# A change to a kernel

A Trainium2 kernel in raw Bass. Each change is traced through the code before it is run; then its result is given, and at the end why.

## The inputs

From the reference program:

~~~python
kernel_name = 'mk_xattn_ffn_d1_seqx_r4_265f0b'
~~~

The reference program's inputs, by name, type and shape:

~~~text
x: float32 [8, 112, 512]
ctx_512: float32 [8, 375, 128]
L0_xattn_Wq: float32 [512, 512]
L0_xattn_Wkv_expand: float32 [1024, 128]
L0_xattn_Wout: float32 [512, 512]
L0_ffn_gate_weight: float32 [8, 512]
L0_ffn_gate_up_weights: float32 [8, 704, 512]
L0_ffn_down_weights: float32 [8, 512, 352]
L0_ffn_shared_gate_up: float32 [1408, 512]
L0_ffn_shared_down: float32 [512, 704]
~~~

## The kernel

This version passes the check below. Parts that the changes do not touch are left out, as marked.

~~~python
import numpy as np
import concourse.bass as bass
from concourse import mybir
from concourse.alu_op_type import AluOpType as ALU
ACT = mybir.ActivationFunctionType
F32 = mybir.dt.float32
U32 = mybir.dt.uint32
I32 = mybir.dt.int32
F32R = mybir.dt.float32r
AX = mybir.AxisListType
P = 128
LN_EPS = 1e-5
MASKED = -3.0e38
class SbufMap:
# ... lines 15 to 21 left out
    def tensor(self, name, shape, dtype=F32):
        return self.inside([self.region(4 * int(np.prod(shape[1:]))), None], name, shape, dtype)
    def inside(self, cursor, name, shape, dtype=F32):
        nbytes = -(-4 * int(np.prod(shape[1:])) // 32) * 32
        t = self.nc.alloc_sbuf_tensor_at(name, shape, dtype, offset=cursor[0])
        cursor[0] += nbytes
        assert cursor[1] is None or cursor[0] <= cursor[1], name
        return t
def build(nc, x, ctxT, wqT, wkvT, woT, gateT, guT, dnT, sguT, sdnT, out):
    NB, SQ, H = x.shape
    L = ctxT.shape[0]
    C = H // P
    HD = 32
    NH = H // HD
    R = P // HD
    E = guT.shape[0]
    F = dnT.shape[1]
    FS = sdnT.shape[0]
    T = NB * SQ
    TOPK = 2
    NT = (TOPK * T + E * (P - 1)) // P
    FK = [(k, min(P, F - k)) for k in range(0, F, P)]
    FSK = [(k, min(P, FS - k)) for k in range(0, FS, P)]
    NJ = len(FSK)
# ... lines 46 to 48 left out
    GU, DN = C * 2 * F, len(FK) * H
    w_exp_at = m.region(4 * E * (GU + DN))
    w_gu = nc.alloc_sbuf_tensor_at("w_gu", [P, E * GU], F32, offset=w_exp_at)
    w_dn = nc.alloc_sbuf_tensor_at("w_dn", [P, E * DN], F32, offset=w_exp_at + 4 * E * GU)
    shared_at = m.region(4 * 2 * (C * 2 * F + len(FK) * H))
    shared_end = m.at
    xres = m.tensor("xres", [SQ, NB, H])
    x2T_at = m.region(4 * C * T)
    ident = m.tensor("ident", [P, P])
    small = [m.at, nc.sbuf_usable_end]
    def loaded_and_split(cursor, name, shape):
        at = cursor[0]
        raw = m.inside(cursor, name, shape)
        lo = nc.alloc_sbuf_tensor_at(name + "_lo", shape, F32R, offset=at)
        return raw, (m.inside(cursor, name + "_hi", shape, F32R), lo)
    w_gate, w_gate2 = loaded_and_split(small, "w_gate", [P, C, E])
    BLK = 4
    NBLK = NB // BLK
    W = BLK * SQ
# ... lines 68 to 78 left out
    lgT = m.inside(small, "lgT", [E, T])
    att = [w_exp_at, shared_at]
    wq_at = att[1] - 2 * 4 * C * H
    w_q, w_q2 = loaded_and_split([wq_at, att[1]], "w_q", [P, C, H])
    w_kv, w_kv2 = loaded_and_split(att, "w_kv", [P, 2 * H])
    w_o, w_o2 = loaded_and_split(att, "w_o", [P, C, H])
    ctx, ctx2 = loaded_and_split(att, "ctx", [P, NB, SQ])
    mask = m.inside(att, "mask", [SQ, C, SQ])
    xn = [m.inside(att, f"xn{i}", [SQ, H]) for i in range(2)]
    xnT = []
    for k, cursor in enumerate((att, [x2T_at, x2T_at + 4 * C * T])):
        xnT.append(tuple(m.inside(cursor, f"xnT{k}_{part}", [P, C, W], F32R) for part in ("hi", "lo")))
    qT = [m.inside(att, f"qT{i}", [P, C, W]) for i in range(NBLK)]
    kT = [m.inside(att, f"kT{i}", [P, C, W]) for i in range(NBLK)]
    v_sb = m.inside(att, "v_sb", [SQ, H])
    score_at = [sg_end, shared_end - 2 * 4 * 2 * H]
    score = [m.inside(score_at, f"score{r}", [SQ, C, SQ]) for r in range(R)]
    prob = [m.inside(att, f"prob{r}", [SQ, C, SQ]) for r in range(R)]
    probT = [m.inside(att, f"probT{r}", [SQ, C, SQ]) for r in range(R)]
    oT = tuple(nc.alloc_sbuf_tensor_at(f"oT_{part}", [P, C, SQ], F32R, offset=at)
               for part, at in (("hi", act0_at), ("lo", act0_at + 4 * W)))
    x2T = (nc.alloc_sbuf_tensor_at("x2T_hi", [P, C, T], F32R, offset=x2T_at),
           nc.alloc_sbuf_tensor_at("x2T_lo", [P, C, T], F32R, offset=wq_at))
    keep = [att[0], wq_at]
    keep_from = keep[0]
    XW = H + 8
    x2n = m.inside(keep, "x2n", [SQ, NB, XW])
    token = x2n[:, :, H:H + 1].bitcast(I32)
    weight = x2n[:, :, H + 1]
    dn_end = [w_exp_at + 4 * (E * GU + (e + 1) * DN) for e in range(E)]
    n_early = sum(end <= keep_from for end in dn_end)
    n_late = sum(end > wq_at for end in dn_end)
    loop = [x2T_at, x2T_at + 4 * C * T]
# ... lines 112 to 123 stand in the diff
    negmax = sb("negmax", [SQ, R, C])
    rowsum = sb("rowsum", [SQ, R, C])
    rrow = sb("rrow", [SQ, R, C])
    bn1, mv1, var1, rstd1 = (sb(n, [SQ, NB, k]) for n, k in (("bn1", 6), ("mv1", 2), ("var1", 1), ("rstd1", 1)))
    bn2, mv2, var2, rstd2 = (sb(n, [SQ, NB, k]) for n, k in (("bn2", 6), ("mv2", 2), ("var2", 1), ("rstd2", 1)))
    minus_half = sb("minus_half", [SQ, 1])
    sb = lambda name, shape, dtype=F32: m.inside(keep, name, shape, dtype)
    tri = sb("tri", [SQ, SQ])
    ones = sb("ones", [SQ, P])
    down8 = sb("down8", [SQ, NB, E])
    below = sb("below", [P, E, E])
    thresh = sb("thresh", [P, E, T // P])
    tile_no = sb("tile_no", [1, NT, E])
    rt = lambda name: sb(name, [SQ, NB, E])
    logit, pexp, prb, eq, cand, oh1, oh2, prb2 = (rt(n) for n in "logit pexp prb eq cand oh1 oh2 prb2".split())
    rv = lambda name: sb(name, [SQ, NB])
    lmax, lsum, lrec, first1, first2 = (rv(n) for n in "lmax lsum lrec first1 first2".split())
    picked = sb("picked", [SQ, NB + 1, E])
    before = sb("before", [SQ, NB + 1, E])
    count = sb("count", [P, E])
    overs = sb("over", [P, E, T // P])
    tiles = sb("tiles", [P, E])
    tilesb = sb("tilesb", [P, E, E])
    base = sb("base", [P, E])
    rank = rt("rank")
    slot = rt("slot")
    slot1 = rt("slot1")
    slot2 = rt("slot2")
# ... lines 152 to 168 stand in the diff
        "ctx_hi ctx_lo wkv_hi wkv_lo wkv_lo2 wq_hi wq_lo wq_lo2 wo_hi wo_lo wg_hi wg_lo wsg_hi wsg_lo wsd_hi wsd_lo "
# ... lines 170 to 182 stand in the diff
            def load_ctx(k):
                at = slice(k * BLK, (k + 1) * BLK)
                sp.dma_start(ctx[:, at, :], ctxT[:, at, 0:SQ]).then_inc(s[f"ctx{k}"], 16)
            load_ctx(0)
            sp.dma_start(xres[:, 0, :], x[0]).then_inc(s["x0"], 16)
            sp.dma_start(w_kv[:, :], wkvT).then_inc(s["wkv"], 16)
            sp.dma_start(xres[:, 1:BLK, :], x[1:BLK].rearrange("b q d -> q b d")).then_inc(s["x0b"], 16)
            sp.dma_start(w_q[:, :, :], wqT.rearrange("(c p) d -> p c d", p=P)).then_inc(s["wq"], 16)
            sp.dma_start(xres[:, BLK:NB, :], x[BLK:NB].rearrange("b q d -> q b d")).then_inc(s["xrest"], 16)
            load_ctx(1)
            sp.dma_start(w_o[:, :, :], woT.rearrange("(c p) d -> p c d", p=P)).then_inc(s["wo"], 16)
            sp.dma_start(w_gate[:, :, :], gateT).then_inc(s["wgate"], 16)
            def load_sg(j):
                k, w = FSK[j]
                for n in range(2):
                    sp.dma_start(w_sg[j % 2][:, :, n * w:(n + 1) * w], sguT[:, :, n * FS + k:n * FS + k + w])\
                        .then_inc(s[f"wsg{j % 2}"], 16)
            def load_sd(j):
                k, w = FSK[j]
                sp.dma_start(w_sd[j % 2][0:w, :], sdnT[k:k + w, :]).then_inc(s[f"wsd{j % 2}"], 16)
            for j in range(2):
                load_sg(j)
                load_sd(j)
# ... lines 206 to 212 stand in the diff
                k2 = F // P * P
                at = w_dn[:, e * DN:(e + 1) * DN].rearrange("p (k d) -> p k d", d=H)
                sp.dma_start(at[:, 0:k2 // P, :],
                             dnT[e, 0:k2, :].rearrange("(k p) d -> p k d", p=P)).then_inc(sem, 16)
                sp.dma_start(at[0:F - k2, k2 // P, :], dnT[e, k2:F, :]).then_inc(sem, 16)
            sp.wait_ge(s["op"], NB)
            def next_sg(j):
                sp.wait_ge(s["sg"], NBLK * (j - 1))
                load_sg(j)
            def next_sd(j):
                sp.wait_ge(s["sdn"], NB * (j - 1))
                load_sd(j)
            def load_x(i):
                sp.dma_start(xs_in[:, 0:H], xs_dram[bass.ds(i * P, P), 0:H]).then_inc(s["xin"], 16)
            for e in range(0, 2):
                load_gu(e, s["we"])
            next_sg(2)
            for e in range(2, 5):
                load_gu(e, s["we"])
            next_sg(3)
            next_sd(2)
            for e in range(5, E):
                load_gu(e, s["we"])
            for e in range(n_early):
                load_dn(e, s["we"])
            next_sg(4)
# ... lines 239 to 245 stand in the diff
            load_x(0)
            for e in range(n_early, E - n_late):
                load_dn(e, s["we"])
            next_sd(5)
            sp.dma_start(dest[:, :, :], xs_dram[:, H:H + 2].bitcast(U32).rearrange("(n p) o -> p n o", p=P),
                         allow_slow_non_contiguous=True).then_inc(s["dest"], 16)
            sp.wait_ge(s["sg"], NBLK * NJ)
            for e in range(E - n_late, E):
                load_dn(e, s["we_late"])
# ... lines 255 to 261 stand in the diff
            start_sum(NB - 1, NB)
            sp.wait_ge(s["Tx"], 2)
            load_x(2)
            sp.wait_ge(s["sres"], NB * NJ)
            start_sum(NB - BLK, NB - 1)
            with sp.Fori(3, NT) as i:
# ... lines 268 to 276 stand in the diff
            def own(ins):
                cnt[0] += 1
                ins.then_inc(s["sel"], 1)
                pool.wait_ge(s["sel"], cnt[0])
            own(pool.memset(ident[:, :], 0.0))
            pool.affine_select(out=ident[:, :], in_=ident[:, :], compare_op=ALU.not_equal, fill=1.0, base=0,
                               pattern=[[-1, P]], channel_multiplier=1).then_inc(s["const"], 1)
            pool.memset(minus_half[:, :], -0.5).then_inc(s["const"], 1)
            pool.memset(no_row[:, :], 0.0).then_inc(s["zt"], 1)
            pool.wait_ge(s["zt"], 1)
            pool.iota(no_row[:, H:H + 1].bitcast(I32), [[0, 1]], base=T, channel_multiplier=1).then_inc(s["zt"], 1)
            own(pool.memset(mask[:, :, :], 0.0))
# ... lines 289 to 291 left out
            def normalised(b):
                r = R - 1
                pool.wait_ge(s["rr"], R * (b + 1))
                pool.tensor_tensor(prob[r][:, :, :], prob[r][:, :, :],
                                   rrow[:, r, :].unsqueeze(2).to_broadcast([SQ, C, SQ]), ALU.mult)\
                    .then_inc(s["prob3"], 1)
            def rstd(n, stats, var, rs, mv, own_sem, done):
                pool.wait_ge(s[stats], n + 1)
                pool.tensor_scalar(var[:, n, :], mv[:, n, 1:2], LN_EPS, 1.0, ALU.add, ALU.mult).then_inc(s[own_sem], 1)
# ... lines 301 to 304 left out
            pool.tensor_tensor(w_kv2[1][:, H:2 * H], w_kv[:, H:2 * H], w_kv2[0][:, H:2 * H].bitcast(F32), ALU.subtract)\
# ... lines 306 to 328 left out
            own(pool.iota(thresh[:, :, :], [[0, E], [P, T // P]], base=0, channel_multiplier=0,
# ... lines 330 to 333 left out
            own(pool.memset(x2n[:, :, H:XW], 0.0))
            pool.iota(token, [[SQ, NB], [0, 1]], base=0, channel_multiplier=1).then_inc(s["tok"], 1)
# ... lines 336 to 341 left out
                rstd(n, "st2", var2, rstd2, mv2, "rs2a", "rs2b")
            pool.wait_ge(s["zero"], 16)
            pool.wait_ge(s["x2n"], NB)
            pool.wait_ge(s["pos"], 2)
            pool.wait_ge(s["tok"], 1)
            def scatter(k, sem):
                for b in range(NB):
                    pool.indirect_dma_start(
                        out=xs_dram[:, :], out_offset=bass.IndirectOffsetOnAxis(ap=slot_i[:, k, b:b + 1], axis=0),
                        in_=x2n[:, b, :], in_offset=None).then_inc(s[sem], 16)
            scatter(0, "scat1")
            pool.wait_ge(s["scat1"], 16 * NB)
# ... lines 354 to 410 stand in the diff
                for c in range(C):
                    ins = pe.transpose(dst[:, c * SQ:(c + 1) * SQ], src[:, c * P:(c + 1) * P], ident[0:SQ, 0:SQ])
                return ins
            def product(dst, terms, start=True, stop=True, first=0, last=None):
                passes = [(a[i], b[j]) for a, b in terms for i, j in ((1, 0), (0, 1), (0, 0))]
                for n, (a, b) in list(enumerate(passes))[first:last]:
                    ins = pe.matmul(dst, a, b, start=start and n == 0, stop=stop and n == len(passes) - 1)
                return ins
            def both(pair, *at):
                return tuple(t[at] for t in pair)
            every = slice(None)
            def t1(n, bank_):
                pe.wait_ge(s["xn"], n + 1)
                transposes(bank_, xn[n % 2]).then_inc(s["T1"], 1)
            def q_proj(k, j, bank_):
                product(bank_[:, 0:W], [(both(w_q2, every, c, slice(j * P, (j + 1) * P)), both(xnT[k], every, c, every))
                                        for c in range(C)]).then_inc(s["Q"], 1)
            def k_proj(k, j, bank_):
                product(bank_[:, 0:W], [(both(w_kv2, every, slice(j * P, (j + 1) * P)),
                                         both(ctx2, every, slice(k * BLK, (k + 1) * BLK), every))]).then_inc(s["K"], 1)
            def v_proj(n):
                product(A[0:SQ, :], [(both(ctx2, every, n, every), both(w_kv2, every, slice(H, 2 * H)))])\
                    .then_inc(s["V"], 1)
            def out_proj(n, first, last):
                pe.wait_ge(s["oT_hi"], n + 1)
                pe.wait_ge(s["oT_lo"], n + 1)
                ins = product(D[0:SQ, :], [(both(oT, every, c, every), both(w_o2, every, c, every))
                                           for c in range(C)], first=first, last=last)
                if last == 3 * C:
                    ins.then_inc(s["op"], 1)
            def t2(n):
                pe.wait_ge(s["x2n"], n + 1)
                for c in range(C):
                    ins = pe.transpose(B[:, c * SQ:(c + 1) * SQ], x2n[:, n, c * P:(c + 1) * P], ident[0:SQ, 0:SQ])
                ins.then_inc(s["T2"], 1)
            def scores(b):
# ... lines 447 to 450 left out
                for r, c in sorted(order) if b == 0 else order:
                    rows = slice(HD * r, HD * (r + 1))
                    ins = pe.matmul(S[r][0:SQ, c * SQ:(c + 1) * SQ], qT[k][rows, c, cols], kT[k][rows, c, cols],
                                    start=True, stop=True)
                    if c == C - 1:
                        ins.then_inc(s["S"], 1)
            def shared_gu(j, t, halves=(0, 1)):
# ... lines 458 to 466 left out
                for h in halves[0:-(-2 * w // P)]:
                    ins = product(dst[h][:, 0:W], [(both(w_sg2[j % 2], every, c, slice(h * P, (h + 1) * P)),
                                                    both(x2T, every, c, cols)) for c in range(C)])
                if halves[-1] == 1:
                    ins.then_inc(s["sg"], 1)
# ... lines 472 to 486 left out
            for what, value in (("wq_hi", 2), ("wq_lo", 1), ("wq_lo2", 1), ("xnT_hi", BLK), ("xnT_lo", BLK)):
                pe.wait_ge(s[what], value)
# ... lines 489 to 514 left out
            for b in range(NB):
# ... lines 516 to 527 left out
                for r in range(R):
# ... lines 529 to 551 left out
                    for c in range(C):
                        ins = pe.transpose((A, B)[r % 2][0:SQ, c * SQ:(c + 1) * SQ], prob[r][:, c, :],
                                           ident[0:SQ, 0:SQ])
                    ins.then_inc(s["PT"], 1)
# ... lines 556 to 558 left out
                for h in range(NH):
# ... lines 560 to 562 left out
                    ins = pe.matmul(CC[HD * r:HD * (r + 1), c * SQ:(c + 1) * SQ], v_sb[:, h * HD:(h + 1) * HD],
                                    probT[r][:, c, :], start=True, stop=True)
                ins.then_inc(s["O"], 1)
# ... lines 566 to 571 left out
            def t_x(i):
                pe.wait_ge(s["xin"], 16 * i + 16)
                for c in range(C):
                    ins = pe.transpose(S[2][:, c * P:(c + 1) * P], xs_in[:, c * P:(c + 1) * P], ident[:, :])
                ins.then_inc(s["Tx"], 1)
            out_bank = (B, CC, D, A)
            def shared_down(j, t):
# ... lines 579 to 583 left out
                for i in range(BLK):
                    n = NB * j + t * BLK + i
                    if n >= BLK:
                        pe.wait_ge(s["sres"], n - BLK + 1)
                    if n == BLK - 1:
                        pe.wait_ge(s["rt"], 1)
                    if n == NB + BLK - 1:
                        pe.wait_ge(s["rk"], 2)
                    product(out_bank[i][0:SQ, :], [(both(act_s2[t], slice(0, w), slice(i * SQ, (i + 1) * SQ)),
                                                    both(w_sd2[j % 2], slice(0, w), every))]).then_inc(s["sdn"], 1)
            def logits(t):
                product((CC, D)[t][0:E, 0:W], [(both(w_gate2, every, c, every), both(x2T, every, c, slice(t * W, (t + 1) * W)))
                                               for c in range(C)]).then_inc(s["lgT"], 1)
# ... lines 597 to 610 left out
            pe.wait_ge(s["lgs"], NBLK)
            for b in range(NB):
                ins = pe.transpose(A[0:SQ, b * E:(b + 1) * E], lgT[:, b * SQ:(b + 1) * SQ], ident[0:E, 0:E])
            ins.then_inc(s["lg"], 1)
# ... lines 615 to 618 left out
            pe.wait_ge(s["trip"], 1)
            pe.wait_ge(s["sres"], NB)
            pe.matmul(A[0:SQ, 0:NB * E], tri[:, :], picked[:, 0:NB, :], start=True, stop=False)
            pe.matmul(A[0:SQ, 0:NB * E], ones[:, 0:SQ], before[:, 0:NB, :], start=False, stop=True).then_inc(s["rank"], 1)
            pe.matmul(A[:, NB * E:(NB + 1) * E], ones[:, :], before[:, NB, :], start=True, stop=True)\
                .then_inc(s["rank"], 1)
# ... lines 625 to 627 left out
            for j in range(3, NJ):
# ... lines 629 to 632 left out
            shared_down(NJ - 1, 0)
            pe.wait_ge(s["sact"], NBLK * NJ)
            t_x(0)
            shared_down(NJ - 1, 1)
            def gate_up(i):
                pe.wait_ge(s["xs_hi"], i + 1)
                pe.wait_ge(s["xs_lo"], i + 1)
                for c in range(C):
                    pe.wait_ge(s["gu_hi"], C * i + c + 1)
                    pe.wait_ge(s["gu_lo"], C * i + c + 1)
                    for n, (x_, w_) in enumerate(((0, 1), (0, 0), (1, 0))):
                        for dst, f0 in ((S[0], 0), (S[1], F)):
# ... lines 645 to 690 stand in the diff
                act.activation(dst, src, ACT.Copy).then_inc(s[sem], 1)
            def as_chunks(b, w=SQ, p=P):
                return b[0:p, 0:C * w].rearrange("p (c q) -> p c q", c=C)
            def hi(dst, src, sem):
                copy_out(dst, src, sem)
            def put_xnT(n, bank_):
                act.wait_ge(s["T1"], n + 1)
                at = n % BLK * SQ
                hi(xnT[n // BLK][0][:, :, at:at + SQ], as_chunks(bank_), "xnT_hi")
            def put_qT(k, j, bank_):
                act.wait_ge(s["Q"], C * k + j + 1)
                copy_out(qT[k][:, j, :], bank_[:, 0:W], "QT")
# ... lines 703 to 705 left out
            def put_v(n):
                act.wait_ge(s["V"], n + 1)
                copy_out(v_sb[:, :], A[0:SQ, :], "Vs")
            def put_x2T(n):
                act.wait_ge(s["T2"], n + 1)
                hi(x2T[0][:, :, n * SQ:(n + 1) * SQ], as_chunks(B), "x2T_hi")
            def sg_hi(j):
                act.wait_ge(s[f"wsg{j % 2}"], 32 * (j // 2 + 1))
                w2 = 2 * FSK[j][1]
                hi(w_sg2[j % 2][0][:, :, 0:w2], w_sg[j % 2][:, :, 0:w2], "wsg_hi")
            def sd_hi(j):
                act.wait_ge(s[f"wsd{j % 2}"], 16 * (j // 2 + 1))
                w = FSK[j][1]
                hi(w_sd2[j % 2][0][0:w, :], w_sd[j % 2][0:w, :], "wsd_hi")
            def exps(b, r):
# ... lines 721 to 723 left out
                for c in range(C):
                    ins = act.activation(prob[r][:, c, :], score[r][:, c, :], ACT.Exp, bias=negmax[:, r, c:c + 1],
                                         accum_out=rowsum[:, r, c:c + 1])
                ins.then_inc(s["exp"], 1)
# ... lines 728 to 788 left out
            def shared_silu(j, t):
                w = FSK[j][1]
                act.wait_ge(s["sg"], NBLK * j + t + 1)
                act.activation(silu_s[t][0:w, :], S[2 * t][0:w, 0:W], ACT.Silu).then_inc(s["ssil"], 1)
            def shared_hi(j, t):
                w = FSK[j][1]
                n = NBLK * j + t
                if j >= 1:
                    act.wait_ge(s["sdn"], NB * (j - 1) + BLK * (t + 1))
                act.wait_ge(s["sact"], n + 1)
                hi(act_s2[t][0][0:w, :], act_s[t][0:w, :], "sact_hi")
            def put_logits(t):
                act.wait_ge(s["lgT"], t + 1)
                copy_out(lgT[:, t * W:(t + 1) * W], (CC, D)[t][0:E, 0:W], "lgs")
# ... lines 803 to 812 left out
            act.wait_ge(s["rt"], 1)
            act.activation(pexp[:, :, :], logit[:, :, :], ACT.Exp).then_inc(s["lexp"], 1)
# ... lines 815 to 818 left out
            sd_hi(2)
            for j in range(2, NJ):
                shared_silu(j, 0)
                shared_hi(j, 0)
                shared_silu(j, 1)
                shared_hi(j, 1)
                if j + 2 < NJ:
                    sg_hi(j + 2)
                if j + 1 < NJ:
                    sd_hi(j + 1)
            def xs_hi(i):
# ... lines 830 to 893 stand in the diff
                dve.bn_stats(bn[:, n, :], xres[:, n, :]).then_inc(s[own_sem], 1)
                dve.wait_ge(s[own_sem], n + 1)
                dve.bn_aggr(mv[:, n, :], bn[:, n, :]).then_inc(s[done], 1)
            def apply(n, dst, mv, rs, ready, done):
                dve.wait_ge(s[ready], n + 1)
                dve.tensor_scalar(dst, xres[:, n, :], mv[:, n, 0:1], rs[:, n, :],
                                  ALU.subtract, ALU.mult).then_inc(s[done], 1)
            def lo(parts, src, hi_sem, value, sem, at):
                dve.wait_ge(s[hi_sem], value)
                hi_, lo_ = (t[at] for t in parts)
                dve.tensor_tensor(lo_, src, hi_.bitcast(F32), ALU.subtract).then_inc(s[sem], 1)
# ... lines 905 to 912 left out
            def xnT_lo(n, bank_):
                at = n % BLK * SQ
                lo(xnT[n // BLK], as_chunks(bank_), "xnT_hi", n + 1, "xnT_lo", (slice(None), slice(None), slice(at, at + SQ)))
            def add_attention(n):
                dve.wait_ge(s["op"], n + 1)
                dve.tensor_tensor(xres[:, n, :], xres[:, n, :], D[0:SQ, :], ALU.add).then_inc(s["x1"], 1)
                dve.wait_ge(s["x1"], n + 1)
                stats(n, bn2, mv2, "bs2", "st2")
            def apply2(n):
                apply(n, x2n[:, n, 0:H], mv2, rstd2, "rs2b", "x2n")
            def x2T_lo(n):
                lo(x2T, as_chunks(B), "x2T_hi", n + 1, "x2T_lo", (slice(None), slice(None), slice(n * SQ, (n + 1) * SQ)))
# ... lines 925 to 930 left out
            def masked(b, r):
                dve.wait_ge(s["S"], R * b + r + 1)
                dve.scalar_tensor_tensor(out=score[r][:, :, :].rearrange("p c k -> p (c k)"),
                                         in0=S[r][0:SQ, 0:C * SQ], scalar=SCALE,
                                         in1=mask[:, :, :].rearrange("p c k -> p (c k)"),
                                         op0=ALU.mult, op1=ALU.add).then_inc(s["ms"], 1)
# ... lines 937 to 948 left out
            whole = slice(None)
# ... lines 950 to 1017 left out
            def shared_act(j, t):
# ... lines 1019 to 1021 left out
                if j >= 1:
                    dve.wait_ge(s["sdn"], NB * (j - 1) + BLK * (t + 1))
                up = S[2 * t + 1][0:w, 0:W] if 2 * w > P else S[2 * t][w:2 * w, 0:W]
                dve.tensor_tensor(act_s[t][0:w, :], up, silu_s[t][0:w, :], ALU.mult).then_inc(s["sact"], 1)
                lo(act_s2[t], act_s[t][0:w, :], "sact_hi", n + 1, "sact_lo", (slice(0, w), whole))
            def add_shared(j, t, banks=range(BLK)):
                for i in banks:
                    b = t * BLK + i
                    dve.wait_ge(s["sdn"], NB * j + b + 1)
                    dve.tensor_tensor(xres[:, b, :], xres[:, b, :], (B, CC, D, A)[i][0:SQ, :], ALU.add)\
                       .then_inc(s["sres"], 1)
            cnt = [0]
            def link(ins):
                cnt[0] += 1
                ins.then_inc(s["rtc"], 1)
                dve.wait_ge(s["rtc"], cnt[0])
# ... lines 1038 to 1049 left out
            dve.wait_ge(s["lg"], 1)
            dve.wait_ge(s["const"], 4)
            dve.wait_ge(s["tok"], 1)
            lg = A[0:SQ, 0:NB * E].rearrange("p (b e) -> p b e", e=E)
            link(dve.tensor_reduce(lmax[:, :], lg, AX.X, ALU.max))
            dve.tensor_tensor(logit[:, :, :], lg, over_e(lmax[:, :]), ALU.subtract).then_inc(s["rt"], 1)
            dve.wait_ge(s["lexp"], 1)
# ... lines 1057 to 1063 left out
            link(dve.tensor_tensor(picked[:, 0:NB, :], oh1[:, :, :], oh2[:, :, :], ALU.add))
            for b in range(NB):
                last = dve.tensor_tensor(before[:, b + 1, :], before[:, b, :], picked[:, b, :], ALU.add)
                if b < NB - 1:
                    link(last)
            last.then_inc(s["trip"], 1)
            add_shared(0, 0)
            shared_act(1, 0)
            add_shared(0, 1)
# ... lines 1073 to 1075 left out
            dve.wait_ge(s["rank"], 2)
            dve.tensor_copy(rank[:, :, :], A[0:SQ, 0:NB * E].rearrange("p (b e) -> p b e", e=E)).then_inc(s["rk"], 1)
            dve.tensor_copy(count[:, :], A[:, NB * E:(NB + 1) * E]).then_inc(s["rk"], 1)
            dve.wait_ge(s["rk"], 2)
            link(dve.tensor_tensor(overs[:, :, :], count[:, :].unsqueeze(2).to_broadcast([P, E, T // P]),
                                   thresh[:, :, :], ALU.is_gt))
            link(dve.tensor_reduce(tiles[:, :], overs[:, :, :], AX.X, ALU.add))
            link(dve.tensor_tensor(tilesb[:, :, :], tiles[:, :].unsqueeze(1).to_broadcast([P, E, E]),
                                   below[:, :, :], ALU.mult))
            link(dve.tensor_reduce(base[:, :], tilesb[:, :, :], AX.X, ALU.add))
            link(dve.scalar_tensor_tensor(out=slot[:, :, :], in0=base[0:SQ, :].unsqueeze(1).to_broadcast([SQ, NB, E]),
                                          scalar=float(P), in1=rank[:, :, :],
                                          op0=ALU.mult, op1=ALU.add))
            link(dve.tensor_tensor(slot1[:, :, :], slot[:, :, :], oh1[:, :, :], ALU.mult))
            link(dve.tensor_tensor(slot2[:, :, :], slot[:, :, :], oh2[:, :, :], ALU.mult))
            with nc.allow_low_precision(reason="slots are whole numbers under 2^24, exact in both types"):
                dve.tensor_reduce(slot_i[:, 0, :], slot1[:, :, :], AX.X, ALU.add).then_inc(s["pos"], 1)
                dve.tensor_reduce(slot_i[:, 1, :], slot2[:, :, :], AX.X, ALU.add).then_inc(s["pos"], 1)
# ... lines 1094 to 1102 stand in the diff
                    add_shared(j - 1, t)
                    shared_act(j, t)
                if j + 2 < NJ:
                    sg_lo(j + 2)
                if j + 1 < NJ:
                    sd_lo(j + 1)
            add_shared(NJ - 1, 0)
# ... lines 1110 to 1158 stand in the diff
    from concourse.bass_utils import run_bass_kernel_spmd
    def by_rows(w):
        t = np.swapaxes(np.asarray(w), -1, -2)
        t = t.reshape(*t.shape[:-2], t.shape[-2] // P, P, t.shape[-1])
        return np.swapaxes(t, -3, -2)
    arrays = {
        "x": x,
        "ctxT": np.asarray(ctx_512).transpose(2, 0, 1),
        "wqT": np.asarray(L0_xattn_Wq).T,
        "wkvT": np.asarray(L0_xattn_Wkv_expand).T,
        "woT": np.asarray(L0_xattn_Wout).T,
        "gateT": by_rows(L0_ffn_gate_weight),
        "guT": by_rows(L0_ffn_gate_up_weights),
        "dnT": np.swapaxes(np.asarray(L0_ffn_down_weights), 1, 2),
        "sguT": by_rows(L0_ffn_shared_gate_up),
        "sdnT": np.asarray(L0_ffn_shared_down).T,
    }
# ... lines 1176 to 1182 stand in the diff
~~~

## The check

Each version is built for the chip and then run in the instruction-level simulator with its race detector on. The run must end, and the outputs must be finite and agree with the reference within bounds. A version can fail by a data race, a semaphore race, a deadlock, NaN or inf, wrong values, a read of memory that it has not written, or a refusal by the build. The simulator fills memory that was never written with NaN and refuses most reads of bytes that still belong to an earlier tile.

## Change 1, to the kernel above

~~~diff
--- before.py
+++ after.py
@@ -112,12 +112,13 @@
     pair = lambda cursor, name, shape: tuple(m.inside(cursor, f"{name}_{part}", shape, F32R) for part in ("hi", "lo"))
     xsT = pair(loop, "xsT", [P, C, P])
     silu_e = m.inside(loop, "silu_e", [P, F])
-    act_e = m.inside(loop, "act_e", [P, len(FK) * P])
-    actT_e = pair(loop, "actT_e", [P, len(FK), P])
+    act_e = m.inside(loop, "act_e", [P, F])
+    actT_split = pair(loop, "actT_split", [P, P])
+    actT_plain = m.inside(loop, "actT_plain", [P, len(FK) - 1, P])
     y_sb = [m.inside(loop, f"y_sb{i}", [P, H]) for i in range(2)]
     parts = [shared_at, shared_end]
     gu2 = pair(parts, "gu", [P, C, 2 * F])
-    dn2 = pair(parts, "dn", [P, len(FK), H])
+    dn2 = pair(parts, "dn", [P, H])
     sb = lambda name, shape, dtype=F32: m.inside(small, name, shape, dtype)
     xs_in = sb("xs_in", [P, XW])
     no_row = xs_in
@@ -152,17 +153,13 @@
     slot_i = m.inside(small, "slot_i", [SQ, TOPK, NB], U32)
     started = sb("started", [1, NT, E])
     eid_f = sb("eid_f", [1, NT])
-    pair_f = sb("pair_f", [1, NT - 1])
     eid = m.inside(small, "eid", [1, NT], I32)
     second_w = m.inside(small, "second_w", [SQ, NB])
     dest = m.inside(small, "dest", [P, NT, 2], U32)
-    dest_i = [m.inside(small, f"dest_i{i}", [P, 2], U32) for i in range(2)]
-    eid2 = m.inside(small, "eid2", [1, NT - 1], I32)
     bank = [nc.alloc_psum_tensor(f"bank{i}", [P, 512], F32) for i in range(8)]
     S = bank[0:4]
     A, B, CC, D = bank[4:8]
     xs_dram = nc.dram_tensor("xs_dram", [NT * P, XW], F32, kind="Internal")
-    sum_dram = nc.dram_tensor("sum_dram", [T + P, H], F32, kind="Internal")
     names = (
         "x0 x0b xrest wq wkv wo wgate ctx0 ctx1 wsg0 wsg1 wsd0 wsd1 we we_late "
         "const zt sel zero "
@@ -170,13 +167,10 @@
         "bs1 st1 rs1a rs1b xn T1 xnT_hi xnT_lo Q QT K KT V Vs "
         "S ms mask exp rr prob prob3 PT probT O oT_hi oT_lo "
         "op x1 bs2 st2 rs2a rs2b x2n T2 x2T_hi x2T_lo "
-        "lgT lgs lg rt rtc lexp trip rank rk pos scat1 w2 scat2 tok ysum0 dest dest_i "
+        "lgT lgs lg rt rtc lexp trip rank rk pos scat1 w2 scat2 tok ysum0 dest "
         "sg ssil sact sact_hi sact_lo sdn sres "
-        "pad pad_act xin Tx xs_hi xs_lo gu_hi gu_lo dn_hi dn_hi2 dn_lo dn_lo2 dn_lo_end eg esil eact Ta aT_hi aT_lo edn ey yst out").split()
+        "xin Tx xs_hi xs_lo gu_hi gu_lo dn_hi dn_lo eg esil eact Ta aT_hi aT_lo aT edn_split edn ey yst").split()
     s = {n: nc.alloc_semaphore(f"s_{n}") for n in names}
-    def wait_alone(eng, sem, value):
-        eng.wait_ge(sem, value)
-        eng.nop(nofuse=True)
     with nc.Block() as block:
         @block.sync
         def _(sp):
@@ -206,7 +200,7 @@
             sp.wait_ge(s["zt"], 2)
             sp.dma_start(xs_dram[:, :].rearrange("(n p) d -> p n d", p=P),
                          no_row[:, :].unsqueeze(1).to_broadcast([P, NT, XW])).then_inc(s["zero"], 16)
-            sp.dma_start(sum_dram[T:T + P, :], no_row[:, 0:H]).then_inc(s["ysum0"], 16)
+            sp.dma_start(out[T:T + P, :], no_row[:, 0:H]).then_inc(s["ysum0"], 16)
             def load_gu(e, sem):
                 sp.dma_start(w_gu[:, e * GU:(e + 1) * GU], guT[e].rearrange("p c f -> p (c f)")).then_inc(sem, 16)
             def load_dn(e, sem):
@@ -239,7 +233,7 @@
             next_sd(3)
             next_sg(5)
             next_sd(4)
-            sp.wait_ge(s["pos"], 4)
+            sp.wait_ge(s["pos"], 3)
             sp.wait_ge(s["scat1"], 16 * NB)
             sp.wait_ge(s["scat2"], 16 * NB)
             sp.wait_ge(s["ysum0"], 16)
@@ -255,7 +249,7 @@
             sp.wait_ge(s["Tx"], 1)
             load_x(1)
             def start_sum(b0, b1):
-                sp.dma_start(sum_dram[b0 * SQ:b1 * SQ, :].rearrange("(b q) d -> q b d", q=SQ), xres[:, b0:b1, :])\
+                sp.dma_start(out[b0 * SQ:b1 * SQ, :].rearrange("(b q) d -> q b d", q=SQ), xres[:, b0:b1, :])\
                     .then_inc(s["ysum0"], 16)
             sp.wait_ge(s["sres"], NB * NJ - BLK + 1)
             start_sum(0, NB - BLK)
@@ -268,9 +262,7 @@
                 sp.wait_ge(s["Tx"], i)
                 load_x(i)
             sp.wait_ge(s["yst"], 16 * NT)
-            sp.dma_start(out.rearrange("b q d -> (b q) d").rearrange("(p n) d -> p (n d)", p=P),
-                         sum_dram[0:T, :].rearrange("(p n) d -> p (n d)", p=P)).then_inc(s["out"], 16)
-            sp.wait_ge(s["out"], 16)
+            sp.wait_ge(s["ysum0"], 16 * 4)
         @block.gpsimd
         def _(pool):
             cnt = [0]
@@ -354,57 +346,15 @@
             pool.tensor_copy(weight, second_w[:, :]).then_inc(s["w2"], 1)
             pool.wait_ge(s["w2"], 1)
             scatter(1, "scat2")
-            def next_dest(i, turn, first=False):
-                if not first:
-                    wait_alone(pool, s["yst"], 16 * (i - 1))
-                pool.tensor_copy(dest_i[turn][:, :], dest[:, bass.ds(i, 1), :]).then_inc(s["dest_i"], 1)
-            def add_y(i, turn, first=False):
-                wait_alone(pool, s["dest_i"], i + 1)
-                wait_alone(pool, s["ey"], i + 1)
-                if first:
-                    pool.wait_ge(s["ysum0"], 16 * 4)
-                else:
-                    wait_alone(pool, s["yst"], 16 * i)
+            pool.wait_ge(s["dest"], 16)
+            pool.wait_ge(s["ysum0"], 16 * 4)
+            for i in range(NT):
+                pool.wait_ge(s["ey"], i + 1)
+                if i >= 1:
+                    pool.wait_ge(s["yst"], 16 * i)
                 pool.indirect_dma_start(
-                    out=sum_dram[:, :], out_offset=bass.IndirectOffsetOnAxis(ap=dest_i[turn][:, 0:1], axis=0),
-                    in_=y_sb[turn][:, :], in_offset=None, compute_op=ALU.add).then_inc(s["yst"], 16)
-            def dn_parts(i, turn, first=False, second=False, third=False):
-                e = pool.value_load(eid[0:1, bass.ds(i, 1)], min_val=0, max_val=E - 1)
-                w = FK[-1][1]
-                last = w_dn[0:w, bass.ds(e * DN + 2 * H, H)]
-                if not first:
-                    next_dest(i - 1, 1 - turn, first=second or third)
-                    pool.wait_ge(s["edn"], len(FK) * i - 1)
-                pool.tensor_copy(dn2[0][0:w, 2, :], last).then_inc(s["dn_hi2"], 1)
-                wait_alone(pool, s["dn_hi2"], i + 1)
-                pool.tensor_tensor(dn2[1][0:w, 2, :], last, dn2[0][0:w, 2, :].bitcast(F32), ALU.subtract)\
-                    .then_inc(s["dn_lo2"], 1)
-                if not first:
-                    add_y(i - 1, 1 - turn, first=second)
-                wait_alone(pool, s["dn_hi"], 2 * (i + 1))
-                pool.tensor_tensor(dn2[1][:, 1, :], w_dn[:, bass.ds(e * DN + H, H)], dn2[0][:, 1, :].bitcast(F32),
-                                   ALU.subtract).then_inc(s["dn_lo2"], 1)
-            assert len(FK) == 3
-            pool.wait_ge(s["pos"], 4)
-            pool.wait_ge(s["we"], 16 * (3 * E - 2 * n_late))
-            pool.wait_ge(s["we_late"], 16 * 2 * n_late)
-            pool.wait_ge(s["sdn"], NB * NJ)
-            rest = FK[-1][1]
-            for t in (dn2[0], dn2[1]):
-                pool.memset(t[rest:P, len(FK) - 1, :].bitcast(F32), 0.0).then_inc(s["pad"], 1)
-            pool.wait_ge(s["pad"], 2)
-            pool.wait_ge(s["dest"], 16)
-            dn_parts(0, 0, first=True)
-            dn_parts(1, 1, second=True)
-            dn_parts(2, 0, third=True)
-            dn_parts(3, 1)
-            with pool.Fori(4, NT - 2, 2) as i:
-                dn_parts(i, 0)
-                dn_parts(i + 1, 1)
-            for i in (NT - 2, NT - 1):
-                next_dest(i, i % 2)
-            for i in (NT - 2, NT - 1):
-                add_y(i, i % 2)
+                    out=out[:, :], out_offset=bass.IndirectOffsetOnAxis(ap=dest[:, i, 0:1], axis=0),
+                    in_=y_sb[i % 2][:, :], in_offset=None, compute_op=ALU.add).then_inc(s["yst"], 16)
         @block.tensor
         def _(pe):
             def transposes(dst, src):
@@ -645,46 +595,48 @@
                             ins = pe.matmul(dst[:, 0:F], xsT[x_][:, c, :], gu2[w_][:, c, f0:f0 + F],
                                             start=c == 0 and n == 0, stop=c == C - 1 and n == 2)
                     ins.then_inc(s["eg"], 1)
-            def down(i, last=False):
+            def expert(i):
+                return pe.value_load(eid[0:1, bass.ds(i, 1)], min_val=0, max_val=E - 1)
+            def down(i, e):
                 pe.wait_ge(s["aT_hi"], i + 1)
                 pe.wait_ge(s["aT_lo"], i + 1)
-                for n, j in enumerate((0, 2, 1)):
-                    if j == 0:
-                        pe.wait_ge(s["dn_hi"], 2 * i + 1)
-                        pe.wait_ge(s["dn_lo"], i + 1)
-                    elif last:
-                        pe.wait_ge(s["dn_lo_end"], n)
-                    else:
-                        pe.wait_ge(s["dn_lo2"], 2 * i + n)
-                    product(A[:, :], [(both(actT_e, every, j, every), both(dn2, every, j, every))],
-                            n == 0, n == 2).then_inc(s["edn"], 1)
+                pe.wait_ge(s["dn_hi"], i + 1)
+                pe.wait_ge(s["dn_lo"], i + 1)
+                product(A[:, :], [(both(actT_split, every, every), both(dn2, every, every))], stop=False).then_inc(s["edn_split"], 1)
+                pe.wait_ge(s["aT"], i + 1)
+                for k, (_, w) in list(enumerate(FK))[1:]:
+                    ins = pe.matmul(A[:, :], actT_plain[0:w, k - 1, :], w_dn[0:w, bass.ds(e * DN + k * H, H)],
+                                    start=False, stop=k == len(FK) - 1)
+                ins.then_inc(s["edn"], 1)
             def t_act(i):
                 pe.wait_ge(s["eact"], i + 1)
-                for j in range(len(FK)):
-                    ins = pe.transpose(S[3][:, j * P:(j + 1) * P], act_e[:, j * P:(j + 1) * P], ident[:, :])
+                for k, (f0, w) in enumerate(FK):
+                    ins = pe.transpose((S[3] if k == 0 else B)[0:w, k * P:(k + 1) * P], act_e[:, f0:f0 + w], ident[:, :])
                 ins.then_inc(s["Ta"], 1)
             gate_up(0)
             t_x(1)
-            pe.wait_ge(s["sres"], NB * NJ - BLK + 1)
-            pe.wait_ge(s["pad"], 2)
-            pe.wait_ge(s["pad_act"], 1)
+            pe.wait_ge(s["sres"], NB * NJ - BLK + 2)
             t_act(0)
             gate_up(1)
             t_x(2)
-            down(0)
+            pe.wait_ge(s["pos"], 3)
+            pe.wait_ge(s["we"], 16 * (3 * E - 2 * n_late))
+            pe.wait_ge(s["we_late"], 16 * 2 * n_late)
+            down(0, expert(0))
             t_act(1)
             with pe.Fori(2, NT - 1) as i:
+                e = expert(i - 1)
                 gate_up(i)
                 t_x(i + 1)
                 pe.wait_ge(s["ey"], i - 1)
-                down(i - 1)
+                down(i - 1, e)
                 t_act(i)
             gate_up(NT - 1)
             pe.wait_ge(s["ey"], NT - 2)
-            down(NT - 2)
+            down(NT - 2, expert(NT - 2))
             t_act(NT - 1)
             pe.wait_ge(s["ey"], NT - 1)
-            down(NT - 1, last=True)
+            down(NT - 1, expert(NT - 1))
         @block.scalar
         def _(act):
             def copy_out(dst, src, sem):
@@ -830,64 +782,54 @@
                 act.wait_ge(s["Tx"], i + 1)
                 hi(xsT[0][:, :, :], as_chunks(S[2], w=P), "xs_hi")
             def expert(i):
-                return act.value_load(eid[0:1, bass.ds(i, 1)], min_val=0, max_val=E - 1)
-            def experts(i):
-                both_ = act.value_load(eid2[0:1, bass.ds(i, 1)], min_val=0, max_val=E * E - 1)
-                return both_ % E, both_ // E
+                return act.value_load(eid[0:1, i:i + 1], min_val=0, max_val=E - 1)
             def gu_hi(e, i, c, first=False):
                 if not first:
                     act.wait_ge(s["eg"], C * (i - 1) + c + 1)
                 hi(gu2[0][:, c, :], w_gu[:, bass.ds(e * GU + c * 2 * F, 2 * F)], "gu_hi")
-            def dn_hi(e, i, j, first=False):
-                if not first:
-                    act.wait_ge(s["edn"], len(FK) * (i - 1) + (1, 3)[j])
-                hi(dn2[0][:, j, :], w_dn[:, bass.ds(e * DN + j * H, H)], "dn_hi")
+            def dn_hi(e, i):
+                if i >= 1:
+                    act.wait_ge(s["edn_split"], i)
+                hi(dn2[0][:, :], w_dn[:, bass.ds(e * DN, H)], "dn_hi")
             def silu(i):
                 act.wait_ge(s["eg"], C * (i + 1))
                 act.activation(silu_e[:, :], S[0][:, 0:F], ACT.Silu).then_inc(s["esil"], 1)
-            def put_y(i, turn):
-                act.wait_ge(s["edn"], len(FK) * (i + 1))
-                act.wait_ge(s["dest_i"], i + 1)
-                act.activation(y_sb[turn][:, :], A[:, :], ACT.Copy, scale=dest_i[turn][:, 1:2].bitcast(F32))\
+            def put_y(i):
+                act.wait_ge(s["edn"], i + 1)
+                if i >= 2:
+                    act.wait_ge(s["yst"], 16 * (i - 1))
+                act.activation(y_sb[i % 2][:, :], A[:, :], ACT.Copy, scale=dest[:, i, 1:2].bitcast(F32))\
                     .then_inc(s["ey"], 1)
-            def aT_hi(i):
+            def put_actT(i):
                 act.wait_ge(s["Ta"], i + 1)
-                hi(actT_e[0][:, :, :], S[3][:, 0:len(FK) * P].rearrange("p (k t) -> p k t", t=P), "aT_hi")
-            def step(i, turn, first=False):
-                e, e_next = experts(i)
-                for c in range(C - 1):
-                    gu_hi(e_next, i + 1, c)
-                silu(i)
-                xs_hi(i + 1)
-                gu_hi(e_next, i + 1, C - 1)
-                dn_hi(e, i, 0, first=first)
-                if not first:
-                    put_y(i - 1, 1 - turn)
-                dn_hi(e, i, 1, first=first)
-                aT_hi(i)
-            act.wait_ge(s["pos"], 4)
+                hi(actT_split[0][:, :], S[3][:, 0:P], "aT_hi")
+                w = FK[-1][1]
+                act.activation(actT_plain[:, 0, :], B[:, P:2 * P], ACT.Copy)
+                act.activation(actT_plain[0:w, 1, :], B[0:w, 2 * P:3 * P], ACT.Copy).then_inc(s["aT"], 1)
+            act.wait_ge(s["pos"], 3)
             act.wait_ge(s["we"], 16 * (3 * E - 2 * n_late))
             xs_hi(0)
+            e = expert(0)
             for c in range(C):
-                gu_hi(expert(0), 0, c, first=True)
+                gu_hi(e, 0, c, first=True)
             act.wait_ge(s["sdn"], NB * NJ)
             act.wait_ge(s["we_late"], 16 * 2 * n_late)
-            step(0, 0, first=True)
-            step(1, 1)
-            assert NT % 2 == 1
-            with act.Fori(2, NT - 2, 2) as i:
-                step(i, 0)
-                step(i + 1, 1)
-            silu(NT - 1)
-            e = expert(NT - 1)
-            dn_hi(e, NT - 1, 0)
-            act.wait_ge(s["edn"], len(FK) * (NT - 2) + 2)
-            w = FK[-1][1]
-            hi(dn2[0][0:w, 2, :], w_dn[0:w, bass.ds(e * DN + 2 * H, H)], "dn_hi")
-            aT_hi(NT - 1)
-            put_y(NT - 2, 1)
-            dn_hi(e, NT - 1, 1)
-            put_y(NT - 1, 0)
+            act.wait_ge(s["dest"], 16)
+            for i in range(NT):
+                if i + 1 < NT:
+                    e_next = expert(i + 1)
+                    for c in range(C - 1):
+                        gu_hi(e_next, i + 1, c)
+                silu(i)
+                if i + 1 < NT:
+                    xs_hi(i + 1)
+                    gu_hi(e_next, i + 1, C - 1)
+                dn_hi(e, i)
+                if i >= 1:
+                    put_y(i - 1)
+                put_actT(i)
+                e = e_next
+            put_y(NT - 1)
         @block.vector
         def _(dve):
             def stats(n, bn, mv, own_sem, done):
@@ -1094,9 +1036,6 @@
             link(dve.tensor_tensor(started[:, :, :], tile_no[:, :, :], base[0:1, :].unsqueeze(1).to_broadcast([1, NT, E]),
                                    ALU.is_ge))
             link(dve.tensor_reduce(eid_f[:, :], started[:, :, :], AX.X, ALU.add))
-            link(dve.scalar_tensor_tensor(out=pair_f[:, :], in0=eid_f[:, 1:NT], scalar=float(E), in1=eid_f[:, 0:NT - 1],
-                                          op0=ALU.mult, op1=ALU.add))
-            dve.tensor_scalar(eid2[:, :], pair_f[:, :], -1.0 - E, None, ALU.add).then_inc(s["pos"], 1)
             dve.tensor_scalar(eid[:, :], eid_f[:, :], -1.0, None, ALU.add).then_inc(s["pos"], 1)
             for j in range(2, NJ):
                 for t in range(NBLK):
@@ -1110,49 +1049,37 @@
             def xs_lo(i):
                 lo(xsT, as_chunks(S[2], P), "xs_hi", i + 1, "xs_lo", (whole, whole, whole))
             def expert(i):
-                return dve.value_load(eid[0:1, bass.ds(i, 1)], min_val=0, max_val=E - 1)
-            def experts(i):
-                both_ = dve.value_load(eid2[0:1, bass.ds(i, 1)], min_val=0, max_val=E * E - 1)
-                return both_ % E, both_ // E
+                return dve.value_load(eid[0:1, i:i + 1], min_val=0, max_val=E - 1)
             def gu_lo(e, i, c):
                 lo(gu2, w_gu[:, bass.ds(e * GU + c * 2 * F, 2 * F)], "gu_hi", C * i + c + 1, "gu_lo", (whole, c, whole))
             def dn_lo(e, i):
-                lo(dn2, w_dn[:, bass.ds(e * DN, H)], "dn_hi", 2 * i + 1, "dn_lo", (whole, 0, whole))
+                lo(dn2, w_dn[:, bass.ds(e * DN, H)], "dn_hi", i + 1, "dn_lo", (whole, whole))
             def expert_act(i):
                 dve.wait_ge(s["esil"], i + 1)
-                dve.tensor_tensor(act_e[:, 0:F], S[1][:, 0:F], silu_e[:, :], ALU.mult).then_inc(s["eact"], 1)
+                dve.tensor_tensor(act_e[:, :], S[1][:, 0:F], silu_e[:, :], ALU.mult).then_inc(s["eact"], 1)
             def aT_lo(i):
-                lo(actT_e, S[3][:, 0:len(FK) * P].rearrange("p (k t) -> p k t", t=P), "aT_hi", i + 1, "aT_lo",
-                   (whole, whole, whole))
-            def step_e(i):
-                e, e_next = experts(i)
-                for c in range(2):
-                    gu_lo(e_next, i + 1, c)
+                lo(actT_split, S[3][:, 0:P], "aT_hi", i + 1, "aT_lo", (whole, whole))
+            xs_lo(0)
+            e = expert(0)
+            for c in range(C - 1):
+                gu_lo(e, 0, c)
+            add_shared(NJ - 1, 1, [BLK - 1, 0])
+            gu_lo(e, 0, C - 1)
+            for i in range(NT):
+                if i + 1 < NT:
+                    e_next = expert(i + 1)
+                    for c in range(2):
+                        gu_lo(e_next, i + 1, c)
                 expert_act(i)
-                xs_lo(i + 1)
-                for c in range(2, C):
-                    gu_lo(e_next, i + 1, c)
+                if i + 1 < NT:
+                    xs_lo(i + 1)
+                    for c in range(2, C):
+                        gu_lo(e_next, i + 1, c)
                 dn_lo(e, i)
                 aT_lo(i)
-            dve.memset(act_e[:, F:len(FK) * P], 0.0).then_inc(s["pad_act"], 1)
-            xs_lo(0)
-            for c in range(C - 1):
-                gu_lo(expert(0), 0, c)
-            add_shared(NJ - 1, 1, [BLK - 1])
-            gu_lo(expert(0), 0, C - 1)
-            step_e(0)
-            add_shared(NJ - 1, 1, range(BLK - 1))
-            with dve.Fori(1, NT - 1) as i:
-                step_e(i)
-            expert_act(NT - 1)
-            e = expert(NT - 1)
-            dn_lo(e, NT - 1)
-            for n, j in ((2, 2), (3, 1)):
-                w = FK[j][1]
-                lo(dn2, w_dn[0:w, bass.ds(e * DN + j * H, H)], "dn_hi", 2 * (NT - 1) + n, "dn_lo_end",
-                   (slice(0, w), j, whole))
-                if j == 2:
-                    aT_lo(NT - 1)
+                if i == 0:
+                    add_shared(NJ - 1, 1, range(1, BLK - 1))
+                e = e_next
 def kernel(x, ctx_512, L0_xattn_Wq, L0_xattn_Wkv_expand, L0_xattn_Wout, L0_ffn_gate_weight,
            L0_ffn_gate_up_weights, L0_ffn_down_weights, L0_ffn_shared_gate_up, L0_ffn_shared_down):
     import concourse.bacc as bacc
@@ -1176,7 +1103,8 @@
     arrays = {n: np.ascontiguousarray(a) for n, a in arrays.items()}
     nc = bacc.Bacc("TRN2", target_bir_lowering=False, num_devices=1, dynamic_dma_scratch_size=8192)
     args = [nc.dram_tensor(n, a.shape, F32, kind="ExternalInput").ap() for n, a in arrays.items()]
-    out = nc.dram_tensor("out", x.shape, F32, kind="ExternalOutput").ap()
+    tokens, width = x.shape[0] * x.shape[1], x.shape[2]
+    out = nc.dram_tensor("out", [tokens + P, width], F32, kind="ExternalOutput").ap()
     build(nc, *args, out)
     result = run_bass_kernel_spmd(nc, [arrays], core_ids=[0])
-    return result.results[0]["out"]
+    return result.results[0]["out"][0:tokens].reshape(x.shape)
~~~

### Trace

1. Hunks in order.
- Loop buffers: `act_e` becomes [P, F]; `actT_e` becomes `actT_split` (f32r pair, [P, P]) and `actT_plain` (fp32, [P, 2, P]); `dn2` becomes [P, H].
- `pair_f`, `dest_i`, `eid2`, `sum_dram` go; semaphores `aT`, `edn_split` are new; `wait_alone` goes.
- SP: sums go to `out` (now [T+P, H]); `pos` wait 4→3; the end waits `yst` 16·NT and `ysum0` 64.
- Pool: only the accumulating scatter remains, unrolled, reading `dest`.
- PE: `down` does chunk 0 split and chunks 1, 2 plain from `w_dn` at a register offset; `t_act` writes S[3] and B; `sres` wait +1→+2.
- ACT: unrolled loop, `put_actT` reads S[3] and B, `put_y` reads `dest`.
- DVE: one `pos` increment removed, unrolled loop, `add_shared` regrouped.
- Host: slices `out[0:tokens]`.

2. `pos`. The increments are two `slot_i` reduces, then `eid`: 3 in total. SP, PE and ACT wait for 3. Pool's `pos` 2 is unchanged. DVE's own `expert(0)` loads `eid` after `add_shared(NJ-1, 0)` and `xs_lo(0)`; `xs_lo(0)` waits `xs_hi` 1, which ACT issues after its `pos` 3 wait. That chain orders the read after the write.

3. `sres` totals. H = 512 follows from `A[:, :]` being 512 wide, so C = 4; NBLK = 2 and BLK = 4 give NB = 8. With N = NB·NJ, `add_shared(NJ-1, 0)` ends at N−4. The list `[3, 0]` gives N−3 (bank A, batch 7) and N−2 (bank B, batch 4); `range(1, 3)` gives N−1 and N. PE waits N−BLK+2 = N−2, so A and B are both read before `t_act(0)` writes B and before `down(0)` writes A. SP's N−3 wait covers batches 0..3 and batch 7, which its next two `start_sum` calls read; its wait for N covers batches 4..6. No cycle: banks A and B need `sdn`, which PE raises in `shared_down(NJ-1, 1)` before `gate_up(0)`.

4. Bank B in the loop. Can `t_act(i)` overwrite B while ACT still copies tile i−1? On PE, `down(i-1)` precedes `t_act(i)` and waits `aT` ≥ i, raised by the last copy of `put_actT(i-1)`. The earlier copy `actT_plain[:, 0, :]` carries no increment; the Trainium skill (PSUM — Partial Sum Buffer) states that the ScalarE queue is strict FIFO, and the increment sits on the later engine instruction. After tile 0's setup DVE reads only CC and D in `add_shared`, so B has one reader.

5. Bank S[3]. ACT reads it in `hi(actT_split[0], S[3][:, 0:P], "aT_hi")`; DVE's `aT_lo` waits `aT_hi` i+1 and then reads it while ACT has moved to B, a different bank. `t_act(i+1)` follows `down(i)`, which waited `aT_lo` i+1. The collision question closes on those waits.

6. `actT_split` and `actT_plain` overwrite. `put_actT(i)` waits `Ta` i+1, raised by the last transpose of `t_act(i)`, which PE issues after `down(i-1)`. The same PSUM page states that matmuls start and complete in program order, so `down(i-1)` has read both buffers. `aT_lo(i)` inherits this through `aT_hi`.

7. Widths. F is not a multiple of P and len(FK) = 3, so the last chunk has w = F−256 rows. `t_act` writes `B[0:w, 256:384]` from `act_e[:, 256:F]`; ACT reads `B[0:w, 2*P:3*P]` and PE reads `actT_plain[0:w, 1, :]` with `w_dn[0:w, e*DN+2H ...]`, the rows `load_dn` wrote as `at[0:F-k2, 2, :]`. No pad byte is read, so removing `pad` and `pad_act` leaves no unwritten read. `act_e[:, :]` is written whole by `expert_act`.

8. `act_e` overwrite. `expert_act(i+1)` follows `aT_lo(i)` on DVE, which waited `aT_hi` i+1, which follows `Ta` i+1. The transposes have finished reading.

9. Accumulation in A. `product(..., stop=False)` sets `start` on pass 0 only; the two plain matmuls add with `start=False`, over all 128 partitions and 512 columns. No other matmul touches A in between. The group mixes f32r and fp32 matmuls; the Trainium skill does not say that this is forbidden, and the accumulate rule depends only on the written-bits, which pass 0 set. Fp32 matmuls already appear for scores, and the plain form is at least as exact as three split passes.

10. Bank A reuse. `down(1)` (trip i = 2) waits `ey` ≥ 1, `put_y(0)` done. `down(NT-2)` waits NT−2, `down(NT-1)` waits NT−1. `put_y(i)` waits `edn` i+1, now one increment per tile.

11. `dn2`. `dn_hi(e, i)` waits `edn_split` ≥ i, raised by the last split pass of `down(i-1)`. `dn_lo(i)` waits `dn_hi` i+1, which covers the lo half and the `we_late` wait. Counts are one per tile on `dn_hi` and `dn_lo`. The first write follows ACT's `sdn` N wait.

12. Cycles. ACT trip i: `gu_hi(i+1, 0..2)` needs `gate_up(i)`; `xs_hi(i+1)` needs `t_x(i+1)`; `dn_hi(i)` and `put_y(i-1)` need `down(i-1)`; `put_actT(i)` needs `t_act(i)`. PE's order is `gate_up(i)`, `t_x(i+1)`, `down(i-1)`, `t_act(i)`, the same. `down(i-1)` needs only ACT and DVE trip i−1 work. For tile 0, PE runs `t_act(0)` before `gate_up(1)`, needing `eact` 1, which DVE raises after `gu_lo(1, 0..1)`; these need only `eg` 1, 2. `put_y(2)` waits `yst` 16; pool's first scatter needs `ysum0` 64, thus `sres` N (DVE after trip 0), `Tx` 2 and the `we_late` loads, all earlier.

13. `yst` waits. Pool issues scatter i only after `yst` ≥ 16i, so one scatter is in flight and every multiple of 16 has one meaning. `put_y(i)` waits 16(i−1): scatter i−2 has read `y_sb[i%2]`. Accumulates into `out` are serialised.

14. `dest`. Pool and ACT each wait `dest` 16 before the first read. Indices are static. Pad slots carry T+partition, inside the P rows that `out[T:T+P]` zeroes, and unique within a scatter. `ysum0` receives zero rows plus three sums: 64.

15. PE's new reads. `pe.value_load(eid...)` follows the `pos` 3 wait; `w_dn` reads follow `we` and `we_late` waits copied from the passing counts. The maximum offset is 7-type bound (E−1)·DN+2H+H = E·DN, the end of `w_dn`. The lines that implement `value_load` and register offsets for matmul are not among the printed ones, nor is register release for NT unrolled loads on ACT and DVE.

16. Space. `act_e`, the transposed buffers and `dn2` all shrink. Their addresses move within the `loop` region, written only after `eg` and `sdn` N waits as before.

17. Weighing. No unordered access, cycle or unwritten read was found. The remaining risks are a build refusal over PE's register-offset operand or register pressure from unrolled loads, then a race on the uncounted copy into `actT_plain[:, 0, :]`. The riskiest new access is `t_act(0)` writing B, closed by `pe.wait_ge(s["sres"], NB * NJ - BLK + 2)` with the order `[BLK - 1, 0]`. The forecast is a pass.

Verdict before the run: it passes the check (chance of passing: 62 in 100).

### Result

The version passed the check. It also gave the right result on a Trainium2 chip.

## Why change 1 passed

A near version failed with a data race:

~~~text
PsumBankConflict: PSUM bank conflict (core 0): DVE READ(bank3) and the earlier Activation READ(bank3) both use PSUM bank 3, partitions 0-31, and nothing orders them: the earlier instruction is Activation instruction #268 and engine DVE is only synchronized with Activation instructions through #266.
Prior Instruction I-2977 : ACT Activation out=[dt.float32@actT_plain_124_set+128:[[256, 96], [1, 128]]] in=[dt.float32@bank3_set+256:[[512, 96], [1, 128]], 0, 1, 0] func=ActivationFunctionType.Copy  update:S[s_aT]++1
[cut]
~~~

From that version to this one:

~~~diff
--- before.py
+++ after.py
@@ -612,9 +612,9 @@
                 pe.wait_ge(s["eact"], i + 1)
                 for k, (f0, w) in enumerate(FK):
-                    ins = pe.transpose(S[3][0:w, k * P:(k + 1) * P], act_e[:, f0:f0 + w], ident[:, :])
+                    ins = pe.transpose((S[3] if k == 0 else B)[0:w, k * P:(k + 1) * P], act_e[:, f0:f0 + w], ident[:, :])
                 ins.then_inc(s["Ta"], 1)
             gate_up(0)
             t_x(1)
-            pe.wait_ge(s["sres"], NB * NJ - BLK + 1)
+            pe.wait_ge(s["sres"], NB * NJ - BLK + 2)
             t_act(0)
             gate_up(1)
@@ -805,6 +805,6 @@
                 hi(actT_split[0][:, :], S[3][:, 0:P], "aT_hi")
                 w = FK[-1][1]
-                act.activation(actT_plain[:, 0, :], S[3][:, P:2 * P], ACT.Copy)
-                act.activation(actT_plain[0:w, 1, :], S[3][0:w, 2 * P:3 * P], ACT.Copy).then_inc(s["aT"], 1)
+                act.activation(actT_plain[:, 0, :], B[:, P:2 * P], ACT.Copy)
+                act.activation(actT_plain[0:w, 1, :], B[0:w, 2 * P:3 * P], ACT.Copy).then_inc(s["aT"], 1)
             act.wait_ge(s["pos"], 3)
             act.wait_ge(s["we"], 16 * (3 * E - 2 * n_late))
@@ -1064,5 +1064,5 @@
             for c in range(C - 1):
                 gu_lo(e, 0, c)
-            add_shared(NJ - 1, 1, [BLK - 1])
+            add_shared(NJ - 1, 1, [BLK - 1, 0])
             gu_lo(e, 0, C - 1)
             for i in range(NT):
@@ -1079,5 +1079,5 @@
                 aT_lo(i)
                 if i == 0:
-                    add_shared(NJ - 1, 1, range(BLK - 1))
+                    add_shared(NJ - 1, 1, range(1, BLK - 1))
                 e = e_next
 def kernel(x, ctx_512, L0_xattn_Wq, L0_xattn_Wkv_expand, L0_xattn_Wout, L0_ffn_gate_weight,
~~~

The weakest place was the PSUM bank holding the transposed activations. `put_actT` raises `aT_hi` after its first copy, then issues two more copies into `actT_plain`. DVE's `aT_lo` waits only for `aT_hi` i+1 and then reads `S[3][:, 0:P]`. In the near version those two copies also read S[3], so a ScalarE read and a VectorE read met in one bank at disjoint columns. The message names the ACT side: I-2977, the copy from `bank3` that raises `s_aT`, instruction #268, with DVE synchronized only through #266, two instructions earlier, likely the `aT_hi` copy. The DVE read is likely `aT_lo`.

The deciding rule is in the Trainium skill (PSUM — Partial Sum Buffer): two engines on one bank × quadrant collide, read against read included, whatever the columns. The message agrees with it.

The line that closes this is `(S[3] if k == 0 else B)`, with ACT's plain copies reading `B`. B is also a shared-expert output bank, so `add_shared(NJ - 1, 1, [BLK - 1, 0])` and the `sres` wait `NB * NJ - BLK + 2` make DVE's reads of A and B finish before `t_act(0)`; omitting that is not run. The kernel before the change had one ACT copy of S[3] per tile, ahead of `aT_hi`.

The trace in hindsight. The forecast was right. Step 5 decided it: DVE reads S[3] while ACT has moved to B; step 3 closed B's first write with `sres` N−2. Step 12 is incomplete at "these need only `eg` 1, 2": `gu_lo(e_next, 1, 0..1)` waits `gu_hi` 5 and 6, which need `eg` 1 and 2, but `eact` 1 also needs `expert_act(0)`, which waits `esil` 1 and so `eg` 4; `gate_up(0)` precedes `t_act(0)`, so no cycle follows. Step 16 is false in placing `dn2` in the `loop` region: it is allocated from `parts`, where only its lo half moves, and its first write still follows ACT's `sdn` N wait. Step 3's H = 512, C = 4 and NB = 8 were inferred. Step 15 rested on unprinted builder behaviour; the passed check and the chip run settle register-offset matmul operands and register pressure, step 9's mixed f32r and fp32 group, and step 4's uncounted copy.

To carry over. When one engine raises a semaphore after the first of several PSUM reads and another engine then reads on that signal, check that the remaining reads are in a different bank or quadrant, or that waits order them and the other engine's read, since disjoint columns still collide. Where data is moved to another bank for this, find the wait that ends that bank's previous use.
